# A change to a kernel

A Trainium2 kernel in raw Bass. Each change is traced through the code before it is run; then its result is given, and at the end why.

## The inputs

From the reference program:

~~~python
kernel_name = 'mk_seq_postln_d1_jaxref_r8_e421c1'
~~~

The reference program's inputs, by name, type and shape:

~~~text
L0_attn_x: float32 [4, 256, 512]
L0_attn_wq: float32 [512, 512]
L0_attn_wk: float32 [512, 512]
L0_attn_wv: float32 [512, 512]
L0_attn_wo: float32 [512, 512]
L0_ffn_w_gate: float32 [1376, 512]
L0_ffn_w_up: float32 [1376, 512]
L0_ffn_w_down: float32 [512, 1376]
~~~

## The kernel

This version passes the check below. Parts that the changes do not touch are left out, as marked.

~~~python
import concourse.bass as bass
from concourse import mybir
from contextlib import ExitStack
F32 = mybir.dt.float32
F32R = mybir.dt.float32r
BF16 = mybir.dt.bfloat16
ALU = mybir.AluOpType
ACT = mybir.ActivationFunctionType
P = 128
B, T, C, H, D = 4, 256, 512, 32, 16
INTER = 1376
NI = -(-INTER // P)
NT = T // P
NTT = B * NT
NC = C // P
SW = 3 * P
BIG = 1.0e30
HUGE = 3.0e38
SLOT = 8 * D
SROWS = 6 * D
QPAIR = 2
OCT = 8
PAIRS = H // QPAIR
OCTS = H // OCT
NP = B * PAIRS
NO = B * OCTS
NQ = NP // 2
MROWS = SROWS + 2 * OCT
Q_AT = (slice(0, 3), slice(3, 6, 2), slice(4, 5))
K_AT = (slice(2, 5), slice(1, 6, 4), slice(0, 1))
PIECE1, PIECE2 = 2, 5
QUARTER = 0.25
TO_HALVES = 2.0 ** 23 - 512
TO_WHOLES = 1024 - QUARTER
FROM_WHOLES = -(2.0 ** 23 + 512)
EPS = 1e-5
HALF = 512
NHALF = B * T // HALF
K_ID = 0
K_MASK = K_ID + P
K_ROT = K_MASK + 2 * P
K_HALF = K_ROT + 4 * NT
NK = K_HALF + 1
LAG_ST, LAG_PV, LAG_M = 7, 10, 5
STEPS = NP + LAG_PV - 1
R_PTS = 8
DENSE = [("proj", m, 0, (0, 1, 4, 5, 0, 1)[m], -1, 0) for m in range(6)] + [("proj", 4 + t, 1, 2 + t, -1, 0) for t in range(NT)]
TURN = []
for b in range(B):
    g = b * PAIRS
    if b:
        DENSE += [("outp", 1, b - 2, 1, g, 2)] if b > 1 else []
    if b + 1 < B:
        DENSE += [("proj", m, b + 1, m % 2, g + 1 + 2 * m, 2) for m in range(6 if b else 4)]
    else:
        DENSE += [("yt", 0, 0, 0, g, 1), ("yt", 1, 0, 1, g + 2, 1), ("yt", 2, 0, 0, g + 3, 1), ("yt", 3, 0, 1, g + 5, 1)]
        DENSE += [("gate", 0, 0, 0, g + 7, 2), ("up", 0, 0, 1, g + 9, 2), ("gate", 1, 0, 0, g + 11, 2), ("up", 1, 0, 1, g + 12, 2)]
    if b:
        DENSE += [("outp", 0, b - 1, 0, g + 14, 2)]
        TURN += [(kind, n, b - 1, g + at) for kind, n, at in (("back", 0, 1), ("back", 1, 3), ("chan", 0, 5), ("back", 2, 9), ("back", 3, 11), ("chan", 1, 13))]
DENSE += [("outp", 1, B - 2, 1, NP, 2), ("yt", 4, 0, 0, NP + 4, 1), ("yt", 5, 0, 1, NP + 5, 1),
          ("outp", 0, B - 1, 0, STEPS, 0), ("outp", 1, B - 1, 1, STEPS, 0), ("yt", 6, 0, 0, STEPS, 0), ("yt", 7, 0, 1, STEPS, 0)]
TURN += [("back", 0, B - 1, NP + 1), ("back", 1, B - 1, NP + 3), ("chan", 0, B - 1, NP + 5),
         ("back", 2, B - 1, STEPS), ("back", 3, B - 1, STEPS), ("chan", 1, B - 1, STEPS)]
GU_STEPS = (3 * PAIRS - 1, 3 * PAIRS + 1, 3 * PAIRS + 8, 3 * PAIRS + 12)
EARLY = 2
def chunks(item):
    return NC if item[0] in ("proj", "outp", "gate", "up") else 1
def ended(g):
    return [i for i in DENSE if i[5] and i[4] + i[5] - 1 == g]
def turned(g):
    return [i for i in TURN if i[3] == g]
UNITS = [(0, c, 1) for c in range(NC)] + [(w, c, 2) for w in (1, 2, 3) for c in range(0, NC, 2)]
def layer(nc, xT, x, wqkvo, wgu, wd, consts, out):
    ctx = ExitStack()
    with ctx:
        def sb(name, shape, dt, where=ctx):
            return where.enter_context(nc.sbuf_tensor(name, shape, dt))
        K = sb("K", [P, NK], F32)
        ident = K[:, K_ID:K_ID + P]
        Y03 = sb("Y03", [P, 4 * C], F32)
        XH, XR, XL = [None] * 2, [None] * 2, [None] * 2
# ... lines 83 to 90 left out
        def y_tile(t):
            return (Y03, Y47)[t // 4][:, (t % 4) * C:(t % 4 + 1) * C]
        ph1 = ctx.enter_context(ExitStack())
        WQH = sb("WQH", [P, 3, NC, C], F32R, ph1)
        WQL = sb("WQL", [P, 3, NC, C], F32R, ph1)
        XH[0] = sb("XH0", [P, NC, T], F32R, ph1)
        with ExitStack() as phx:
            XR[0] = sb("XR0", [P, NC, T], F32, phx)
        XL[0] = sb("XL0", [P, NC, T], F32R, ph1)
        T1 = sb("T1", [P, 2, C], F32, ph1)
        RQ = sb("RQ", [P, 4, C], F32, ph1)
        QS = sb("QS", [P, 2, NT, H // 2 * P], BF16, ph1)
        QT = [sb(f"QT{o}", [P, 2, OCT, T], BF16, ph1) for o in range(OCTS)]
        with ExitStack() as ph0:
            w_raw = sb("w_raw", [P, 4, NC, C], F32, ph0)
        PTS = sb("PTS", [P, R_PTS, SW], F32, ph1)
        OT = sb("OT", [P, H // 4, T], F32, ph1)
        ON = sb("ON", [P, NT, C], F32, ph1)
        OH = sb("OH", [P, NC, T], F32R, ph1)
        OL = sb("OL", [P, NC, T], F32R, ph1)
        V = sb("V", [P, 2, NT, H, 32], F32, ph1)
        WOH = sb("WOH", [P, NC, C], F32R, ph1)
        WOL = sb("WOL", [P, NC, C], F32R, ph1)
        RES = sb("RES", [P, NT, C], F32, ph1)
        MT = sb("MT", [P, 2, T], BF16, ph1)
        MP = sb("MP", [P, 2, NT, 2, OCT], BF16, ph1)
        nb = sb("nb", [P, 2, NT, OCT], F32, ph1)
        identb = sb("identb", [P, NT, P], BF16, ph1)
        maskb = sb("maskb", [P, NT, P], BF16, ph1)
        SM = sb("SM", [P, 2, SW], BF16, ph1)
# ... lines 121 to 132 left out
        NS = 4
        GH = sb("GH", [P, NS, 2 * NC * P], F32R)
        GL = sb("GL", [P, NS, 2 * NC * P], F32R)
        gu_raw = sb("gu_raw", [P, 2, 2 * NC * P], F32)
        YH = [sb("YH0", [P, NC, HALF], F32R)]
        YL = [sb("YL0", [P, NC, HALF], F32R)]
# ... lines 139 to 147 left out
        IQ = sb("IQ", [P, NI * B * T], F32R)
        DH = sb("DH", [P, NI, C], F32R)
        DL = sb("DL", [P, NI, C], F32R)
        bank = [ctx.enter_context(nc.psum_tensor(f"bank{i}", [P, 512], F32)) for i in range(4)]
        s_pair = ctx.enter_context(nc.psum_tensor("s_pair", [P, 2, 512], F32))
        st_pair = ctx.enter_context(nc.psum_tensor("st_pair", [P, 2, 512], F32))
        bank += [s_pair[:, 0, :], s_pair[:, 1, :], st_pair[:, 0, :], st_pair[:, 1, :]]
        bAV, bTR = bank[2], bank[3]
# ... lines 156 to 162 left out
        S = {n: ctx.enter_context(nc.semaphore("s_" + n)) for n in names}
        block = ctx.enter_context(nc.Block())
        def wait(eng, name, value):
            if not (isinstance(value, int) and value <= 0):
                eng.wait_ge(S[name], value)
        def slots(n, m, half, at):
            a, t = divmod(m, NT)
            return QS[:, a, t, :].rearrange("p (h k d) -> p h k d", k=8, d=D)[:, :, at, :]
        def rotated(m, half):
            heads = slice(half * (H // 2), (half + 1) * (H // 2))
            return RQ[:, m, :].rearrange("p (h o d) -> p h o d", o=1, d=D)[:, heads, :, :]
        @block.sync
        def _(sp):
            def load_xt(b):
                wait(sp, "proj", (b - 1) * 4)
                wait(sp, "vals", (b - 1) * NT)
                sp.dma_start(XR[b % 2][:, :, :], xT[b].rearrange("(c p) t -> p c t", p=P)).then_inc(S[f"xt_in{b % 2}"], 16)
            def load_xn(b):
                wait(sp, "y_out", b * NT)
                sp.dma_start(RES[:, :, :], x[b].rearrange("(t p) c -> p t c", p=P)).then_inc(S["xn_in"], 16)
            def stacks(k):
                b, o = divmod(k, OCTS)
                wait(sp, "stt", 4 * (k - OCTS) + 4)
                for a in range(2):
                    for t in range(NT):
                        sp.wait_ge(S["lo"], b * 8 + (o // 2) * 4 + a * NT + t + 1)
                        sp.dma_start_transpose(QT[o][:, a, :, t * P:(t + 1) * P],
                                               QS[:, a, t, (o % 2) * OCT * P:(o % 2 + 1) * OCT * P]).then_inc(S[f"stk{o}"], 16)
            def load_gu(i, slot):
                sp.wait_ge(S["vals"], NT * B)
                wait(sp, "gu_lo", i - 1)
                sp.dma_start(gu_raw[:, slot, :], wgu[bass.ds(i, 1)].rearrange("o p n -> p (o n)")).then_inc(S[f"gu_in{slot}"], 16)
            def load_wd(i, slot):
                wait(sp, "wd_lo", i - 1)
                sp.dma_start(wd_raw[:, slot, :], wd[bass.ds(i, 1)].rearrange("o p n -> p (o n)")).then_inc(S[f"wd_in{slot}"], 16)
            for c in range(NC):
                sp.dma_start(XR[0][:, c, :], xT[0, c * P:(c + 1) * P]).then_inc(S[f"x_in{c}"], 16)
            for u in range(NC, len(UNITS)):
                w, c, n = UNITS[u]
                sp.dma_start(w_raw[:, w, c:c + n, :], wqkvo[w, c * P:(c + n) * P].rearrange("(c p) n -> p c n", p=P)).then_inc(S[f"w_in{u}"], 16)
                if u == NC + 1:
                    sp.dma_start(K[:, :], consts).then_inc(S["k_in"], 16)
            load_xt(1)
            load_xn(0)
            for k in range(NO):
                stacks(k)
                if k == 1:
                    load_xt(2)
                if k == 6:
                    load_xt(3)
                if k == 11:
                    load_xn(1)
                if k == 12:
                    load_gu(0, 0)
                    load_gu(1, 1)
# ... lines 218 to 221 left out
            for i in range(OCTS):
                sp.wait_ge(S[f"stk{i}"], 64 * B)
            load_wd(0, 0)
            load_wd(1, 1)
# ... lines 226 to 237 left out
            for t in range(NTT):
                sp.wait_ge(S["z_out"], t + 1)
                sp.dma_start(out[t * P:(t + 1) * P, :], o[:, t % 2, :]).then_inc(S[f"stored{t % 2}"], 16)
            for r in range(2):
                sp.wait_ge(S[f"stored{r}"], 16 * NTT // 2)
        @block.gpsimd
        def _(pool):
# ... lines 245 to 248 left out
            def split_gu(i, raw, slot):
                pool.wait_ge(S["gu_hi"], i + 1)
                nc.gpsimd.tensor_tensor(GL[:, slot, :], gu_raw[:, raw, :], GH[:, slot, :].bitcast(F32), ALU.subtract).then_inc(S["gu_lo"], 1)
            def split_wd(i, slot):
                pool.wait_ge(S["wd_hi"], i + 1)
                at = bass.ds(i, 1)
                nc.gpsimd.tensor_tensor(DL[:, at, :].rearrange("p o n -> p (o n)"), wd_raw[:, slot, :],
                                        DH[:, at, :].rearrange("p o n -> p (o n)").bitcast(F32), ALU.subtract).then_inc(S["wd_lo"], 1)
            def x_lo(n):
                pool.wait_ge(S["xh"], n)
                nc.gpsimd.tensor_tensor(XL[n % 2][:, :, :], XR[n % 2][:, :, :], XH[n % 2][:, :, :].bitcast(F32), ALU.subtract).then_inc(S["xl"], 1)
            def rest(n, half, m):
                pool.wait_ge(S["hi"], n * 8 + half * 4 + m + 1)
                nc.gpsimd.tensor_tensor(rotated(m, half), rotated(m, half), slots(n, m, half, slice(PIECE1, PIECE1 + 1)), ALU.subtract).then_inc(S["rest"], 1)
            def rstd(n, t):
                pool.wait_ge(S["ln_var"], n * NT + t + 1)
                nc.gpsimd.tensor_tensor(mv[:, t, 3:4], mv[:, t, 2:3], K[:, K_HALF:K_HALF + 1], ALU.pow).then_inc(S["ln_rstd"], 1)
# ... lines 266 to 301 left out
        def _(act):
            def w_hi(u):
                w, c, n = UNITS[u]
                act.wait_ge(S[f"w_in{u}"], 16)
                nc.scalar.activation(WQH[:, w, c:c + n, :] if w < 3 else WOH[:, c:c + n, :], w_raw[:, w, c:c + n, :], ACT.Copy).then_inc(S["w_hi"], 1)
            def x_hi_first(c):
                act.wait_ge(S[f"x_in{c}"], 16)
                nc.scalar.activation(XH[0][:, c, :], XR[0][:, c, :], ACT.Copy).then_inc(S["xh0"], 1)
            def x_hi(n):
                act.wait_ge(S[f"xt_in{n % 2}"], (n + 1) // 2 * 16)
                wait(act, "proj", (n - 1) * 4)
                wait(act, "vals", (n - 1) * NT)
                nc.scalar.activation(XH[n % 2][:, :, :], XR[n % 2][:, :, :], ACT.Copy).then_inc(S["xh"], 1)
            def sine(n, m, at):
                a, t = divmod(m, NT)
                act.wait_ge(S["proj"], n * 4 + m + 1)
                wait(act, "rope", n * 4 + m - 1)
                sin = K[:, K_ROT + 4 * t + 2 * a + 1:K_ROT + 4 * t + 2 * a + 2]
                nc.scalar.activation(T1[:, m % 2, :], bank[at][:, :], ACT.Copy, scale=sin).then_inc(S["t1"], 1)
            def values(n, t, at):
                act.wait_ge(S["vals"], n * NT + t + 1)
                wait(act, "pv", (n - 1) * (H // 4))
                act.wait_ge(S["v_init"], 4)
                nc.scalar.activation(V[:, n % 2, t, :, 0:D], bank[at][:, :].rearrange("p (h d) -> p h d", d=D), ACT.Copy).then_inc(S["v_sb"], 1)
            def first_piece(n, half, m):
                act.wait_ge(S["rope"], n * 4 + m + 1)
                for i in range(2):
                    wait(act, f"stk{i}" if half else f"stk{2 + i}", 64 * (n + half))
                at = (Q_AT, K_AT)[m // NT][0]
                nc.scalar.activation(slots(n, m, half, at), rotated(m, half).broadcast_to((P, H // 2, 3, D)), ACT.Copy).then_inc(S["hi"], 1)
            def second_piece(n, half, m):
                act.wait_ge(S["rest"], n * 8 + half * 4 + m + 1)
                at = (Q_AT, K_AT)[m // NT][1]
                nc.scalar.activation(slots(n, m, half, at), rotated(m, half).broadcast_to((P, H // 2, 2, D)), ACT.Copy).then_inc(S["mid"], 1)
            def max_out(g):
                act.wait_ge(S["mt_t"], g + 1)
                wait(act, f"mq{g % 2}", 16 * (g // 2))
                nc.scalar.activation(MT[0:2 * OCT, g % 2, :], bAV[0:2 * OCT, T:T + P].bitcast(BF16), ACT.Copy).then_inc(S["mt_c"], 1)
                act.wait_ge(S["mt_c"], g + 1)
                act.dma_start(QT[g % OCTS][SROWS:MROWS, 0, :, :],
                              MT[0:2 * OCT, g % 2, :].rearrange("p (o t) -> p o t", o=1).broadcast_to((2 * OCT, OCT, T))).then_inc(S[f"mq{g % 2}"], 16)
            def exps(p):
                act.wait_ge(S["stt"], p + 1)
                wait(act, "pv", (2 * p - R_PTS) // 4 + 1)
                u = 2 * p % R_PTS
                nc.scalar.activation(PTS[:, u:u + 2, :], st_pair[:, :, 0:SW], ACT.Exp, scale=-1.0).then_inc(S["pr"], 1)
            def pv_out(q):
                act.wait_ge(S["pv"], q + 1)
                n, g = divmod(q, H // 4)
                wait(act, "ob", n * 4 - (NT if g < H // 8 else 0))
                nc.scalar.activation(OT[:, g, :], bAV[:, 0:T], ACT.Copy).then_inc(S["ot"], 1)
            def chan_hi(n, k):
                act.wait_ge(S["oT"], n * 2 + k + 1)
                wait(act, "yp", n * NT)
                nc.scalar.activation(OH[:, 2 * k:2 * k + 2, :], bTR[:, :].rearrange("p (c t) -> p c t", c=2), ACT.Copy).then_inc(S["oh"], 1)
            def y_hi(t, at):
                half, r = divmod(t, NTT // NHALF)
                act.wait_ge(S["yt"], t + 1)
                nc.scalar.activation(YH[half][:, :, r * P:(r + 1) * P], bank[at][:, :].rearrange("p (c t) -> p c t", c=NC), ACT.Copy).then_inc(S["yh"], 1)
            def evacuate(item):
                kind, n, b, at = item[:4]
# ... lines 363 to 368 left out
                elif kind == "gate":
                    act.wait_ge(S["g_mm"], n + 1)
                    act.wait_ge(S["lo"], 8 * B)
                    nc.scalar.activation(f_sil[:, n, :], bank[at][:, :], ACT.Copy).then_inc(S["gu_out"], 1)
                elif kind == "up":
                    act.wait_ge(S["u_mm"], n + 1)
                    for i in range(OCTS):
                        act.wait_ge(S[f"stk{i}"], 64 * B)
                    nc.scalar.activation(f_v[:, n, :], bank[at][:, :], ACT.Copy).then_inc(S["gu_out"], 1)
            def split_gu(i, raw, slot, used):
                act.wait_ge(S[f"gu_in{raw}"], (i - raw) * 8 + 16)
                wait(act, "u_mm", used)
                nc.scalar.activation(GH[:, slot, :], gu_raw[:, raw, :], ACT.Copy).then_inc(S["gu_hi"], 1)
            def split_wd(i, slot):
                act.wait_ge(S[f"wd_in{slot}"], (i - slot) * 8 + 16)
                nc.scalar.activation(DH[:, bass.ds(i, 1), :].rearrange("p o n -> p (o n)"), wd_raw[:, slot, :], ACT.Copy).then_inc(S["wd_hi"], 1)
            for c in range(NC):
                act.dma_start(w_raw[:, 0, c, :], wqkvo[0, c * P:(c + 1) * P]).then_inc(S[f"w_in{c}"], 16)
# ... lines 387 to 392 left out
            for name, dst, at in (("ident", identb, K_ID), ("mask", maskb, K_MASK + P)):
                twice = K[:, at:at + P].rearrange("p (o k) -> p o k", o=1).broadcast_to((P, NT, P))
                nc.scalar.activation(dst[:, :, :], twice, ACT.Copy).then_inc(S[name], 1)
            sine(0, 0, DENSE[0][3])
            w_hi(6)
# ... lines 398 to 416 left out
            for g in range(STEPS):
                b, s = divmod(g, PAIRS)
                if LAG_M <= g <= NP + 1 and (g - LAG_M) % 4 == 0:
                    max_out((g - LAG_M) // 4)
                if LAG_ST <= g < NP + LAG_ST:
                    exps(g - LAG_ST)
                if g >= LAG_PV and g % 2 == 0:
                    pv_out((g - LAG_PV) // 2)
                if b < B:
                    for m in {1: [0], 2: [1], 3: [2], 4: [3]}.get(s, []):
                        first_piece(b, 1, m)
                        if m:
                            second_piece(b, 1, m - 1)
                    if s == 4:
# ... lines 431 to 448 left out
            def silu(n, slot):
                src = f_sil[:, slot, :] if isinstance(n, int) and n < EARLY else bG[slot][:, :]
                act.wait_ge(S["g_mm"], n + 1)
                if isinstance(n, int) and n < EARLY:
                    act.wait_ge(S["gu_out"], 2 * n + 1)
                elif isinstance(n, int) and n < 4:
                    act.wait_ge(S["uv"], n - 1)
                nc.scalar.activation(f_sil[:, slot, :], src, ACT.Silu, scale=1.0 / 128).then_inc(S["sil"], 1)
            def magnitude_and_sign(n):
                act.wait_ge(S["f_clip"], n + 1)
                nc.scalar.activation(f_a[:, :], f_c[:, :], ACT.Abs).then_inc(S["f_abs"], 1)
                nc.scalar.activation(f_s[:, :], f_c[:, :], ACT.Sign).then_inc(S["f_sgn"], 1)
# ... lines 461 to 494 left out
            for t in range(NTT):
                r = t % 2
                act.wait_ge(S["dn"], t + 1)
                if t >= 2:
                    act.wait_ge(S["o_clip"], t - 1)
                nc.scalar.activation(d_sb[:, r, :], bD[r][:, :], ACT.Copy, scale=128.0).then_inc(S["d_out"], 1)
                act.wait_ge(S["o_clip"], t + 1)
                nc.scalar.activation(d_a[:, r, :], d_c[:, r, :], ACT.Abs).then_inc(S["o_abs"], 1)
                nc.scalar.activation(d_s[:, r, :], d_c[:, r, :], ACT.Sign).then_inc(S["o_sgn"], 1)
        @block.vector
        def _(dve):
            def w_lo(u):
                w, c, n = UNITS[u]
                dve.wait_ge(S["w_hi"], u + 1)
                c = slice(c, c + n)
                hi, lo = (WQH[:, w, c, :], WQL[:, w, c, :]) if w < 3 else (WOH[:, c, :], WOL[:, c, :])
                nc.vector.tensor_tensor(lo, w_raw[:, w, c, :], hi.bitcast(F32), ALU.subtract).then_inc(S["w_lo"], 1)
            def rotate(n, m, at):
                a, t = divmod(m, NT)
                dve.wait_ge(S["t1"], n * 4 + m + 1)
                wait(dve, "lo", (n - 1) * 8 + 4 + m + 1)
                cos = K[:, K_ROT + 4 * t + 2 * a:K_ROT + 4 * t + 2 * a + 1]
                src = bank[at][:, :].rearrange("p (h e d) -> p h e d", e=2, d=D // 2)
                sn = T1[:, m % 2, :].rearrange("p (h e d) -> p h e d", e=2, d=D // 2)
                dst = RQ[:, m, :].rearrange("p (h e d) -> p h e d", e=2, d=D // 2)
                nc.vector.scalar_tensor_tensor(out=dst[:, :, 0, :], in0=src[:, :, 0, :], scalar=cos, in1=sn[:, :, 1, :],
                                               op0=ALU.mult, op1=ALU.subtract)
                nc.vector.scalar_tensor_tensor(out=dst[:, :, 1, :], in0=src[:, :, 1, :], scalar=cos, in1=sn[:, :, 0, :],
                                               op0=ALU.mult, op1=ALU.add).then_inc(S["rope"], 1)
            def third_piece(n, half, m):
                dve.wait_ge(S["mid"], n * 8 + half * 4 + m + 1)
                at = (Q_AT, K_AT)[m // NT][2]
                nc.vector.tensor_tensor(slots(n, m, half, at), rotated(m, half), slots(n, m, half, slice(PIECE2, PIECE2 + 1)), ALU.subtract).then_inc(S["lo"], 1)
            def maximum(p):
                dve.wait_ge(S["sc"], p + 1)
                g, u = divmod(2 * p, OCT)
                if u == 0:
                    wait(dve, "mp", g - 1)
                for half in range(2):
                    for t, cols in ((0, slice(0, P)), (1, slice(P, SW))):
                        above = K[:, K_MASK + P:K_MASK + 2 * P] if t == 0 else K[:, K_MASK:K_MASK + 2 * P]
                        last = nc.vector.tensor_tensor_reduce(out=SM[:, half, cols], in0=s_pair[:, half, cols], in1=above, scale=1.0, scalar=HUGE,
                                                              op0=ALU.add, op1=ALU.min, accum_out=nb[:, g % 2, t, u + half:u + half + 1])
                last.then_inc(S["mx"], 1)
            def max_pieces(g):
                dve.wait_ge(S["mx"], 4 * g + 4)
                wait(dve, "mt_t", g - 1)
                r = g % 2
                nc.vector.tensor_scalar(MP[:, r, :, 0, :], nb[:, r, :, :], -1.0, None, ALU.mult).then_inc(S["mp0"], 1)
                dve.wait_ge(S["mp0"], g + 1)
                nc.vector.scalar_tensor_tensor(out=MP[:, r, :, 1, :], in0=nb[:, r, :, :], scalar=-1.0, in1=MP[:, r, :, 0, :],
                                               op0=ALU.mult, op1=ALU.subtract).then_inc(S["mp"], 1)
            def normalise(n, u):
                half, t = divmod(u, NT)
                dve.wait_ge(S["ob"], n * 4 + u + 1)
                src = bTR[:, :].rearrange("p (h d) -> p h d", d=32)
                r = rden[:, u, :].rearrange("p (h o) -> p h o", o=1)
                nc.vector.reciprocal(r, src[:, :, D:D + 1]).then_inc(S["rd"], 1)
                wait(dve, "oT", n * 2)
                dve.wait_ge(S["rd"], n * 4 + u + 1)
                nc.vector.tensor_tensor(ON[:, t, half * (C // 2):(half + 1) * (C // 2)].rearrange("p (h d) -> p h d", d=D),
                                        src[:, :, 0:D], r.broadcast_to((P, H // 2, D)), ALU.mult).then_inc(S["on"], 1)
            def chan_lo(n, k):
                dve.wait_ge(S["oh"], n * 2 + k + 1)
                nc.vector.tensor_tensor(OL[:, 2 * k:2 * k + 2, :], bTR[:, :].rearrange("p (c t) -> p c t", c=2),
                                        OH[:, 2 * k:2 * k + 2, :].bitcast(F32), ALU.subtract).then_inc(S["ol"], 1)
            def residual(n, t, at):
                dve.wait_ge(S["xn_in"], n * 16 + 16)
                dve.wait_ge(S["yp"], n * NT + t + 1)
                nc.vector.tensor_tensor(RES[:, t, :], bank[at][:, :], RES[:, t, :], ALU.add).then_inc(S["res"], 1)
                dve.wait_ge(S["res"], n * NT + t + 1)
                nc.vector.bn_stats(st[:, t, :], RES[:, t, :]).then_inc(S["ln_dve"], 1)
                dve.wait_ge(S["ln_dve"], n * 2 * NT + 2 * t + 1)
                nc.vector.bn_aggr(mv[:, t, 0:2], st[:, t, :]).then_inc(S["ln_dve"], 1)
                dve.wait_ge(S["ln_dve"], n * 2 * NT + 2 * t + 2)
                nc.vector.tensor_scalar(mv[:, t, 2:3], mv[:, t, 1:2], EPS, None, ALU.add).then_inc(S["ln_var"], 1)
            def layernorm(n, t):
                dve.wait_ge(S["ln_rstd"], n * NT + t + 1)
                nc.vector.tensor_scalar(y_tile(n * NT + t), RES[:, t, :], mv[:, t, 0:1], mv[:, t, 3:4],
                                        ALU.subtract, ALU.mult).then_inc(S["y_out"], 1)
            def y_lo(t, at):
                half, r = divmod(t, NTT // NHALF)
                dve.wait_ge(S["yh"], t + 1)
                nc.vector.tensor_tensor(YL[half][:, :, r * P:(r + 1) * P], bank[at][:, :].rearrange("p (c t) -> p c t", c=NC),
                                        YH[half][:, :, r * P:(r + 1) * P].bitcast(F32), ALU.subtract).then_inc(S["yl"], 1)
            def use(item):
                kind, n, b, at = item[:4]
                if kind == "proj" and n < 4:
                    rotate(b, n, at)
                elif kind == "back":
                    normalise(b, n)
                elif kind == "chan":
                    chan_lo(b, n)
                elif kind == "outp":
                    residual(b, n, at)
                elif kind == "yt":
                    y_lo(n, at)
# ... lines 592 to 636 left out
            def silu_up(n, slot, v):
                early = isinstance(n, int) and n < EARLY
                dve.wait_ge(S["sil"], n + 1)
                dve.wait_ge(S["gu_out" if early else "u_mm"], 2 * n + 2 if early else n + 1)
                nc.vector.tensor_tensor(f_v[:, v, :], f_sil[:, slot, :], f_v[:, v, :] if early else bU[slot][:, :], ALU.mult).then_inc(S["uv"], 1)
            def whole(src, halves, wholes, sem, count):
                nc.vector.tensor_scalar(halves, src, -QUARTER, TO_HALVES, ALU.add, ALU.add).then_inc(S[sem], 1)
                dve.wait_ge(S[sem], count + 1)
                nc.vector.tensor_scalar(wholes, halves, TO_WHOLES, FROM_WHOLES, ALU.add, ALU.add).then_inc(S[sem], 1)
                dve.wait_ge(S[sem], count + 2)
            def truncate(n, at, v):
                dve.wait_ge(S["uv"], n + 1)
                nc.vector.tensor_scalar(f_c[:, :], f_v[:, v, :], -128.0, 127.0, ALU.max, ALU.min).then_inc(S["f_clip"], 1)
                dve.wait_ge(S["f_abs"], n + 1)
                whole(f_a[:, :], f_n[:, 0, :], f_n[:, 1, :], "f_whole", n * 2)
                dve.wait_ge(S["f_sgn"], n + 1)
                nc.vector.tensor_tensor(IQ[:, bass.ds(at, HALF)], f_n[:, 1, :], f_s[:, :], ALU.mult).then_inc(S["iq"], 1)
# ... lines 654 to 681 left out
            def clip(t):
                dve.wait_ge(S["d_out"], t + 1)
                nc.vector.tensor_scalar(d_c[:, t % 2, :], d_sb[:, t % 2, :], -128.0, 127.0, ALU.max, ALU.min).then_inc(S["o_clip"], 1)
            def second_layernorm(t):
                r = t % 2
                dve.wait_ge(S["z_rstd"], t + 1)
                if t >= 2:
                    dve.wait_ge(S[f"stored{r}"], 16 * (t // 2))
                nc.vector.tensor_scalar(o[:, r, :], z[:, r, :], mz[:, r, 0:1], mz[:, r, 3:4], ALU.subtract, ALU.mult).then_inc(S["z_out"], 1)
# ... lines 691 to 709 left out
        def _(pe):
            def product(dst, c, ah, al, bh, bl):
                nc.tensor.matmul(dst, ah, bh, start=(c == 0), stop=False)
                nc.tensor.matmul(dst, ah, bl, start=False, stop=False)
                return nc.tensor.matmul(dst, al, bh, start=False, stop=(c == NC - 1))
            def wait_read(item):
                name, n, b = item[:3]
                sem, count = {"proj": ("rope", 4 * b + n + 1) if n < 4 else ("v_sb", NT * b + n - 3), "outp": ("res", NT * b + n + 1),
                              "yt": ("yl", n + 1), "gate": ("gu_out", 2 * n + 1), "up": ("gu_out", 2 * n + 2),
                              "back": ("on", 4 * b + n + 1), "chan": ("ol", 2 * b + n + 1)}[name]
                pe.wait_ge(S[sem], count)
            def bank_free(item):
                before = [i for i in DENSE[:DENSE.index(item)] if i[3] == item[3]]
                if before:
                    wait_read(before[-1])
            def turn_free(item):
                if TURN.index(item):
                    wait_read(TURN[TURN.index(item) - 1])
            def weights_by_y(dst, slot, k, c, half):
                wh, wl = (m[:, slot, :].rearrange("p (k c n) -> p k c n", k=2, c=NC) for m in (GH, GL))
                return product(dst[:, :], c, wh[:, k, c, :], wl[:, k, c, :], YH[half][:, c, :], YL[half][:, c, :])
            def strips(dst, slot, k, which):
                for c in which:
                    last = weights_by_y(dst, slot, k, c, 0)
                return last
            def dense(item, c):
# ... lines 736 to 739 left out
                if what == "proj":
# ... lines 741 to 745 left out
                    elif c == 0:
                        pe.wait_ge(S["xl"], m - 1)
                    pe.wait_ge(S["w_lo"], c + 1 if w == 0 else NC + 2 * (w - 1) + c // 2 + 1)
                    tok = slice(t * P, (t + 1) * P)
                    last = product(dst[:, :], c, XH[m % 2][:, c, tok], XL[m % 2][:, c, tok], WQH[:, w, c, :], WQL[:, w, c, :])
                    done = "proj" if w < 2 else "vals"
                elif what == "outp":
                    if c == 0:
                        pe.wait_ge(S["w_lo"], NC + 6)
                        pe.wait_ge(S["ol"], m * 2 + 2)
                    tok = slice(n * P, (n + 1) * P)
                    last = product(dst[:, :], c, OH[:, c, tok], OL[:, c, tok], WOH[:, c, :], WOL[:, c, :])
# ... lines 758 to 768 left out
                    done = "yt"
                if c == chunks(item) - 1:
                    last.then_inc(S[done], 1)
            def turn(item):
                what, n, m, _ = item
                turn_free(item)
                if what == "back":
                    half, t = divmod(n, NT)
                    groups = H // 8
                    pe.wait_ge(S["ot"], m * 2 * groups + (half + 1) * groups)
                    for g in range(groups):
                        last = nc.tensor.transpose(bTR[:, g * P:(g + 1) * P], OT[:, half * groups + g, t * P:(t + 1) * P], ident)
                    last.then_inc(S["ob"], 1)
                else:
                    pe.wait_ge(S["on"], m * 4 + 2 * (n + 1))
                    for i in range(2):
                        for t in range(NT):
                            last = nc.tensor.transpose(bTR[:, i * T + t * P:i * T + (t + 1) * P],
                                                       ON[:, t, (2 * n + i) * P:(2 * n + i + 1) * P], ident)
                    last.then_inc(S["oT"], 1)
            def maxima(g):
                pe.wait_ge(S["mp"], g + 1)
                if g == 0:
                    pe.wait_ge(S["v_sb"], 2 * NT)
                wait(pe, "ot", (4 * g + LAG_M - 1 - LAG_PV) // 2 + 1)
                for t in range(NT):
                    last = nc.tensor.transpose(bAV[0:2 * OCT, T + t * P // 2:T + (t + 1) * P // 2].bitcast(BF16),
                                               MP[:, g % 2, t, :, :].rearrange("p k h -> p (k h)"), identb[:, 0, :])
                last.then_inc(S["mt_t"], 1)
            def scores(p):
                b, j = divmod(p, PAIRS)
                o = j // 4
                if j % 4 == 0:
                    pe.wait_ge(S[f"stk{o}"], 64 * (b + 1))
                wait(pe, "mx", p)
                for half in range(2):
                    q = QT[o][0:SROWS, 0, (2 * j + half) % OCT, :]
                    k = QT[o][0:SROWS, 1, (2 * j + half) % OCT, :]
                    to = s_pair[:, half, :]
                    nc.tensor.matmul(to[:, 0:P], q[:, 0:P], k[:, 0:P], start=True, stop=True)
                    last = nc.tensor.matmul(to[:, P:SW], q[:, P:T], k[:, 0:T], start=True, stop=True)
                last.then_inc(S["sc"], 1)
            def shifted(p):
                b, j = divmod(p, PAIRS)
                g = p // 4
                if p % 4 == 0:
                    pe.wait_ge(S[f"mq{g % 2}"], 16 * (g // 2 + 1))
                wait(pe, "pr", p)
                for half in range(2):
                    q = QT[g % OCTS][0:MROWS, 0, (2 * j + half) % OCT, :]
                    k = QT[g % OCTS][0:MROWS, 1, (2 * j + half) % OCT, :]
                    to = st_pair[:, half, :]
                    nc.tensor.matmul(to[:, 0:T], maskb[:, 0, :], identb[:, :, :], start=True, stop=False)
                    nc.tensor.matmul(to[:, P:T], k[:, P:T], q[:, P:T], start=False, stop=False)
                    nc.tensor.matmul(to[:, 0:P], k[:, 0:P], q[:, 0:P], start=False, stop=True)
                    last = nc.tensor.matmul(to[:, T:SW], k[:, 0:P], q[:, P:T], start=True, stop=True)
                last.then_inc(S["stt"], 1)
            def pv(q):
                b, g = divmod(q, H // 4)
                wait(pe, "ot", q)
                wait(pe, "mt_c", min((2 * q + LAG_PV - LAG_M) // 4 + 1, NO))
                pe.wait_ge(S["pr"], 2 * q + 2)
                if g == 0:
                    pe.wait_ge(S["v_sb"], b * NT + NT)
                for key, to, blocks in ((0, slice(0, T), slice(0, 3, 2)), (1, slice(P, T), slice(1, 2))):
                    for r in range(4):
                        h = 4 * g + r
                        probs = PTS[:, h % R_PTS, :].rearrange("p (k q) -> p k q", q=P)[:, blocks, :]
                        last = nc.tensor.matmul(bAV[32 * r:32 * r + 32, to], V[:, b % 2, key, h, :], probs,
                                                start=(key == 0), stop=(key == 1))
                last.then_inc(S["pv"], 1)
            def gate(n, i, slot, half, bank):
                pe.wait_ge(S["gu_lo"], i + 1)
                if not (isinstance(n, int) and n < 4):
                    pe.wait_ge(S["sil"], n - 1)
                for c in range(NC):
                    last = weights_by_y(bG[bank], slot, 0, c, half)
                last.then_inc(S["g_mm"], 1)
            def up(n, slot, half, bank):
                if not (isinstance(n, int) and n < 4):
                    pe.wait_ge(S["uv"], n - 1)
                for c in range(NC):
                    last = weights_by_y(bU[bank], slot, 1, c, half)
                last.then_inc(S["u_mm"], 1)
            pe.wait_ge(S["v_init"], 2)
            for n in (16, 8):
# ... lines 855 to 864 left out
            for at in (2, 3):
                wait_read(DENSE[at])
            for g in range(STEPS):
                if g < NP:
                    scores(g)
                if LAG_M <= g <= NP + 1 and (g - LAG_M) % 4 == 0:
                    maxima((g - LAG_M) // 4)
                if LAG_ST <= g < NP + LAG_ST:
                    shifted(g - LAG_ST)
                if g >= LAG_PV and g % 2 == 0:
                    pv((g - LAG_PV) // 2)
                for item in DENSE:
                    k, n = g - item[4], item[5]
                    if item[4] >= 0 and 0 <= k < n:
                        for c in range(chunks(item) * k // n, chunks(item) * (k + 1) // n):
                            dense(item, c)
                for item in turned(g):
                    turn(item)
                if g == NP + 2:
                    pe.wait_ge(S["mx"], NP)
                    gate(2, 2, 2, 0, 0)
                if g == NP + LAG_ST:
# ... lines 887 to 889 left out
            turn(TURN[-3])
            pe.wait_ge(S["pr"], NP)
            strips(bU[0], 2, 1, (0, 1))
            turn(TURN[-2])
# ... lines 894 to 914 left out
            for t in range(NTT):
                wait(pe, "d_out", t - 1)
                for i in range(NI):
                    if t == 0 and i == 0:
# ... lines 919 to 927 left out
                    last = nc.tensor.matmul(bD[t % 2][:, :], a, DL[:, i, :], start=False, stop=(i == NI - 1))
                last.then_inc(S["dn"], 1)
def kernel(**inputs):
    import numpy as np
    import concourse.bacc as bacc
    from concourse.bass_utils import run_bass_kernel_spmd
    def pairs_apart(w):
        return w.reshape(H, D // 2, 2, C).transpose(0, 2, 1, 3).reshape(C, C)
    def padded(w):
        return np.concatenate([w, np.zeros((NI * P - INTER, C), w.dtype)])
# ... lines 938 to 953 left out
    for name, v in (("xT", xs.transpose(0, 2, 1)), ("x", xs), ("wqkvo", wqkvo), ("wgu", gu), ("wd", wd), ("consts", k)):
        v = np.ascontiguousarray(v)
        arrays[name] = v
        args.append(nc.dram_tensor(name, v.shape, mybir.dt.from_np(v.dtype), kind="ExternalInput").ap())
    args.append(nc.dram_tensor("out", (B * T, C), F32, kind="ExternalOutput").ap())
# ... lines 959 to 962 left out
~~~

## The check

Each version is built for the chip and then run in the instruction-level simulator with its race detector on. The run must end, and the outputs must be finite and agree with the reference within bounds. A version can fail by a data race, a semaphore race, a deadlock, NaN or inf, wrong values, a read of memory that it has not written, or a refusal by the build. The simulator fills memory that was never written with NaN and refuses most reads of bytes that still belong to an earlier tile.

## Change 1, to the kernel above

~~~diff
--- before.py
+++ after.py
@@ -24,7 +24,6 @@
 OCTS = H // OCT
 NP = B * PAIRS
 NO = B * OCTS
-NQ = NP // 2
 MROWS = SROWS + 2 * OCT
 Q_AT = (slice(0, 3), slice(3, 6, 2), slice(4, 5))
 K_AT = (slice(2, 5), slice(1, 6, 4), slice(0, 1))
@@ -41,10 +40,11 @@
 K_ROT = K_MASK + 2 * P
 K_HALF = K_ROT + 4 * NT
 NK = K_HALF + 1
-LAG_ST, LAG_PV, LAG_M = 7, 10, 5
-STEPS = NP + LAG_PV - 1
-R_PTS = 8
+LAG_ST, LAG_PV, LAG_M = 7, 11, 5
+STEPS = NP + LAG_PV - 3
+R_PTS = 10
 DENSE = [("proj", m, 0, (0, 1, 4, 5, 0, 1)[m], -1, 0) for m in range(6)] + [("proj", 4 + t, 1, 2 + t, -1, 0) for t in range(NT)]
+OUT_STEPS = (("back", 0, 1), ("back", 1, 3), ("chan", 0, 5), ("back", 2, 9), ("back", 3, 11), ("chan", 1, 13))
 TURN = []
 for b in range(B):
     g = b * PAIRS
@@ -57,10 +57,12 @@
         DENSE += [("gate", 0, 0, 0, g + 7, 2), ("up", 0, 0, 1, g + 9, 2), ("gate", 1, 0, 0, g + 11, 2), ("up", 1, 0, 1, g + 12, 2)]
     if b:
         DENSE += [("outp", 0, b - 1, 0, g + 14, 2)]
-        TURN += [(kind, n, b - 1, g + at) for kind, n, at in (("back", 0, 1), ("back", 1, 3), ("chan", 0, 5), ("back", 2, 9), ("back", 3, 11), ("chan", 1, 13))]
+    for at in range(PAIRS):
+        TURN += [("max", 0, (g + at - LAG_M) // 4, g + at)] if g + at >= LAG_M and at % 4 == LAG_M % 4 else []
+        TURN += [(kind, n, b - 1, g + at) for kind, n, t in OUT_STEPS if b and t == at]
 DENSE += [("outp", 1, B - 2, 1, NP, 2), ("yt", 4, 0, 0, NP + 4, 1), ("yt", 5, 0, 1, NP + 5, 1),
           ("outp", 0, B - 1, 0, STEPS, 0), ("outp", 1, B - 1, 1, STEPS, 0), ("yt", 6, 0, 0, STEPS, 0), ("yt", 7, 0, 1, STEPS, 0)]
-TURN += [("back", 0, B - 1, NP + 1), ("back", 1, B - 1, NP + 3), ("chan", 0, B - 1, NP + 5),
+TURN += [("max", 0, NO - 1, NP + 1), ("back", 0, B - 1, NP + 1), ("back", 1, B - 1, NP + 3), ("chan", 0, B - 1, NP + 5),
          ("back", 2, B - 1, STEPS), ("back", 3, B - 1, STEPS), ("chan", 1, B - 1, STEPS)]
 GU_STEPS = (3 * PAIRS - 1, 3 * PAIRS + 1, 3 * PAIRS + 8, 3 * PAIRS + 12)
 EARLY = 2
@@ -69,7 +71,7 @@
 def ended(g):
     return [i for i in DENSE if i[5] and i[4] + i[5] - 1 == g]
 def turned(g):
-    return [i for i in TURN if i[3] == g]
+    return [i for i in TURN if i[3] == g and i[0] != "max"]
 UNITS = [(0, c, 1) for c in range(NC)] + [(w, c, 2) for w in (1, 2, 3) for c in range(0, NC, 2)]
 def layer(nc, xT, x, wqkvo, wgu, wd, consts, out):
     ctx = ExitStack()
@@ -97,7 +99,7 @@
         with ExitStack() as phx:
             XR[0] = sb("XR0", [P, NC, T], F32, phx)
         XL[0] = sb("XL0", [P, NC, T], F32R, ph1)
-        T1 = sb("T1", [P, 2, C], F32, ph1)
+        T1 = sb("T1", [P, C], F32, ph1)
         RQ = sb("RQ", [P, 4, C], F32, ph1)
         QS = sb("QS", [P, 2, NT, H // 2 * P], BF16, ph1)
         QT = [sb(f"QT{o}", [P, 2, OCT, T], BF16, ph1) for o in range(OCTS)]
@@ -168,6 +170,8 @@
         def slots(n, m, half, at):
             a, t = divmod(m, NT)
             return QS[:, a, t, :].rearrange("p (h k d) -> p h k d", k=8, d=D)[:, :, at, :]
+        def sine_part(n, m):
+            return ON[:, 0, :] if n == 0 and m % 2 else T1[:, :]
         def rotated(m, half):
             heads = slice(half * (H // 2), (half + 1) * (H // 2))
             return RQ[:, m, :].rearrange("p (h o d) -> p h o d", o=1, d=D)[:, heads, :, :]
@@ -315,12 +319,12 @@
             def sine(n, m, at):
                 a, t = divmod(m, NT)
                 act.wait_ge(S["proj"], n * 4 + m + 1)
-                wait(act, "rope", n * 4 + m - 1)
+                wait(act, "rope", n * 4 + m - (0 if n else 1))
                 sin = K[:, K_ROT + 4 * t + 2 * a + 1:K_ROT + 4 * t + 2 * a + 2]
-                nc.scalar.activation(T1[:, m % 2, :], bank[at][:, :], ACT.Copy, scale=sin).then_inc(S["t1"], 1)
+                nc.scalar.activation(sine_part(n, m), bank[at][:, :], ACT.Copy, scale=sin).then_inc(S["t1"], 1)
             def values(n, t, at):
                 act.wait_ge(S["vals"], n * NT + t + 1)
-                wait(act, "pv", (n - 1) * (H // 4))
+                wait(act, "pv", (n - 1) * OCTS)
                 act.wait_ge(S["v_init"], 4)
                 nc.scalar.activation(V[:, n % 2, t, :, 0:D], bank[at][:, :].rearrange("p (h d) -> p h d", d=D), ACT.Copy).then_inc(S["v_sb"], 1)
             def first_piece(n, half, m):
@@ -336,20 +340,20 @@
             def max_out(g):
                 act.wait_ge(S["mt_t"], g + 1)
                 wait(act, f"mq{g % 2}", 16 * (g // 2))
-                nc.scalar.activation(MT[0:2 * OCT, g % 2, :], bAV[0:2 * OCT, T:T + P].bitcast(BF16), ACT.Copy).then_inc(S["mt_c"], 1)
+                nc.scalar.activation(MT[0:2 * OCT, g % 2, :], bTR[0:2 * OCT, 0:P].bitcast(BF16), ACT.Copy).then_inc(S["mt_c"], 1)
                 act.wait_ge(S["mt_c"], g + 1)
                 act.dma_start(QT[g % OCTS][SROWS:MROWS, 0, :, :],
                               MT[0:2 * OCT, g % 2, :].rearrange("p (o t) -> p o t", o=1).broadcast_to((2 * OCT, OCT, T))).then_inc(S[f"mq{g % 2}"], 16)
             def exps(p):
                 act.wait_ge(S["stt"], p + 1)
-                wait(act, "pv", (2 * p - R_PTS) // 4 + 1)
+                wait(act, "pv", (p - R_PTS // 2) // 4 + 1)
                 u = 2 * p % R_PTS
                 nc.scalar.activation(PTS[:, u:u + 2, :], st_pair[:, :, 0:SW], ACT.Exp, scale=-1.0).then_inc(S["pr"], 1)
-            def pv_out(q):
-                act.wait_ge(S["pv"], q + 1)
-                n, g = divmod(q, H // 4)
-                wait(act, "ob", n * 4 - (NT if g < H // 8 else 0))
-                nc.scalar.activation(OT[:, g, :], bAV[:, 0:T], ACT.Copy).then_inc(S["ot"], 1)
+            def pv_out(o):
+                act.wait_ge(S["pv"], o + 1)
+                n, g = divmod(o, OCTS)
+                wait(act, "ob", n * 4 - (NT if g < OCTS // 2 else 0))
+                nc.scalar.activation(OT[:, 2 * g:2 * g + 2, :], bAV[:, :].rearrange("p (g t) -> p g t", g=2), ACT.Copy).then_inc(S["ot"], 1)
             def chan_hi(n, k):
                 act.wait_ge(S["oT"], n * 2 + k + 1)
                 wait(act, "yp", n * NT)
@@ -420,8 +424,8 @@
                     max_out((g - LAG_M) // 4)
                 if LAG_ST <= g < NP + LAG_ST:
                     exps(g - LAG_ST)
-                if g >= LAG_PV and g % 2 == 0:
-                    pv_out((g - LAG_PV) // 2)
+                if g >= LAG_PV and (g - LAG_PV) % 4 == 0:
+                    pv_out((g - LAG_PV) // 4)
                 if b < B:
                     for m in {1: [0], 2: [1], 3: [2], 4: [3]}.get(s, []):
                         first_piece(b, 1, m)
@@ -515,7 +519,7 @@
                 wait(dve, "lo", (n - 1) * 8 + 4 + m + 1)
                 cos = K[:, K_ROT + 4 * t + 2 * a:K_ROT + 4 * t + 2 * a + 1]
                 src = bank[at][:, :].rearrange("p (h e d) -> p h e d", e=2, d=D // 2)
-                sn = T1[:, m % 2, :].rearrange("p (h e d) -> p h e d", e=2, d=D // 2)
+                sn = sine_part(n, m).rearrange("p (h e d) -> p h e d", e=2, d=D // 2)
                 dst = RQ[:, m, :].rearrange("p (h e d) -> p h e d", e=2, d=D // 2)
                 nc.vector.scalar_tensor_tensor(out=dst[:, :, 0, :], in0=src[:, :, 0, :], scalar=cos, in1=sn[:, :, 1, :],
                                                op0=ALU.mult, op1=ALU.subtract)
@@ -716,7 +720,7 @@
                 name, n, b = item[:3]
                 sem, count = {"proj": ("rope", 4 * b + n + 1) if n < 4 else ("v_sb", NT * b + n - 3), "outp": ("res", NT * b + n + 1),
                               "yt": ("yl", n + 1), "gate": ("gu_out", 2 * n + 1), "up": ("gu_out", 2 * n + 2),
-                              "back": ("on", 4 * b + n + 1), "chan": ("ol", 2 * b + n + 1)}[name]
+                              "max": ("mt_c", b + 1), "back": ("on", 4 * b + n + 1), "chan": ("ol", 2 * b + n + 1)}[name]
                 pe.wait_ge(S[sem], count)
             def bank_free(item):
                 before = [i for i in DENSE[:DENSE.index(item)] if i[3] == item[3]]
@@ -772,10 +776,18 @@
             def turn(item):
                 what, n, m, _ = item
                 turn_free(item)
-                if what == "back":
+                if what == "max":
+                    pe.wait_ge(S["mp"], m + 1)
+                    if m == 0:
+                        pe.wait_ge(S["v_sb"], 2 * NT)
+                    for t in range(NT):
+                        last = nc.tensor.transpose(bTR[0:2 * OCT, t * P // 2:(t + 1) * P // 2].bitcast(BF16),
+                                                   MP[:, m % 2, t, :, :].rearrange("p k h -> p (k h)"), identb[:, 0, :])
+                    last.then_inc(S["mt_t"], 1)
+                elif what == "back":
                     half, t = divmod(n, NT)
                     groups = H // 8
-                    pe.wait_ge(S["ot"], m * 2 * groups + (half + 1) * groups)
+                    pe.wait_ge(S["ot"], m * OCTS + (half + 1) * OCTS // 2)
                     for g in range(groups):
                         last = nc.tensor.transpose(bTR[:, g * P:(g + 1) * P], OT[:, half * groups + g, t * P:(t + 1) * P], ident)
                     last.then_inc(S["ob"], 1)
@@ -786,15 +798,6 @@
                             last = nc.tensor.transpose(bTR[:, i * T + t * P:i * T + (t + 1) * P],
                                                        ON[:, t, (2 * n + i) * P:(2 * n + i + 1) * P], ident)
                     last.then_inc(S["oT"], 1)
-            def maxima(g):
-                pe.wait_ge(S["mp"], g + 1)
-                if g == 0:
-                    pe.wait_ge(S["v_sb"], 2 * NT)
-                wait(pe, "ot", (4 * g + LAG_M - 1 - LAG_PV) // 2 + 1)
-                for t in range(NT):
-                    last = nc.tensor.transpose(bAV[0:2 * OCT, T + t * P // 2:T + (t + 1) * P // 2].bitcast(BF16),
-                                               MP[:, g % 2, t, :, :].rearrange("p k h -> p (k h)"), identb[:, 0, :])
-                last.then_inc(S["mt_t"], 1)
             def scores(p):
                 b, j = divmod(p, PAIRS)
                 o = j // 4
@@ -823,19 +826,19 @@
                     nc.tensor.matmul(to[:, 0:P], k[:, 0:P], q[:, 0:P], start=False, stop=True)
                     last = nc.tensor.matmul(to[:, T:SW], k[:, 0:P], q[:, P:T], start=True, stop=True)
                 last.then_inc(S["stt"], 1)
-            def pv(q):
-                b, g = divmod(q, H // 4)
-                wait(pe, "ot", q)
-                wait(pe, "mt_c", min((2 * q + LAG_PV - LAG_M) // 4 + 1, NO))
-                pe.wait_ge(S["pr"], 2 * q + 2)
+            def pv(o):
+                b, g = divmod(o, OCTS)
+                wait(pe, "ot", o)
+                pe.wait_ge(S["pr"], 4 * o + 4)
                 if g == 0:
                     pe.wait_ge(S["v_sb"], b * NT + NT)
-                for key, to, blocks in ((0, slice(0, T), slice(0, 3, 2)), (1, slice(P, T), slice(1, 2))):
-                    for r in range(4):
-                        h = 4 * g + r
-                        probs = PTS[:, h % R_PTS, :].rearrange("p (k q) -> p k q", q=P)[:, blocks, :]
-                        last = nc.tensor.matmul(bAV[32 * r:32 * r + 32, to], V[:, b % 2, key, h, :], probs,
-                                                start=(key == 0), stop=(key == 1))
+                for quad in range(2):
+                    for key, at, n, blocks in ((0, 0, T, slice(0, 3, 2)), (1, P, P, slice(1, 2))):
+                        for r in range(4):
+                            h = OCT * g + 4 * quad + r
+                            probs = PTS[:, (b * H + h) % R_PTS, :].rearrange("p (k q) -> p k q", q=P)[:, blocks, :]
+                            last = nc.tensor.matmul(bAV[32 * r:32 * r + 32, quad * T + at:quad * T + at + n], V[:, b % 2, key, h, :], probs,
+                                                    start=(key == 0), stop=(key == 1))
                 last.then_inc(S["pv"], 1)
             def gate(n, i, slot, half, bank):
                 pe.wait_ge(S["gu_lo"], i + 1)
@@ -868,11 +871,11 @@
                 if g < NP:
                     scores(g)
                 if LAG_M <= g <= NP + 1 and (g - LAG_M) % 4 == 0:
-                    maxima((g - LAG_M) // 4)
+                    turn([i for i in TURN if i[0] == "max" and i[3] == g][0])
                 if LAG_ST <= g < NP + LAG_ST:
                     shifted(g - LAG_ST)
-                if g >= LAG_PV and g % 2 == 0:
-                    pv((g - LAG_PV) // 2)
+                if g >= LAG_PV and (g - LAG_PV) % 4 == 0:
+                    pv((g - LAG_PV) // 4)
                 for item in DENSE:
                     k, n = g - item[4], item[5]
                     if item[4] >= 0 and 0 <= k < n:
~~~

### Trace

1. The diff in order, with P=128, B=4, PAIRS=16, OCTS=4, NP=64, NO=16.
   - Constants: NQ dropped, LAG_PV 10→11, STEPS 73→72, R_PTS 8→10 (PTS grows).
   - TURN: "max" entries join the bTR chain, and `turned` filters them out.
   - T1 goes from two rows to one. `sine_part` uses ON[:,0,:] for image 0 with odd m. The `rope` wait in `sine` changes.
   - `values` waits on `pv` in octs.
   - `max_out` reads bTR (bank 3) instead of bAV (bank 2).
   - `exps`, `pv_out`: one `pv` or `ot` increment per 8 heads, over the whole of bAV.
   - PE: `wait_read` gains "max", `turn` absorbs `maxima`, `pv` handles two quads, and the step loop fires every fourth step.

2. Steps. `pv` fires at g=11,15,…,71, so o=0..15; `range(72)` includes 71. `shifted` ends at g=70, and the g==71 branch `g == NP + LAG_ST` is still reached. `max` index 0 is at step 5, index 3 at 17, index 14 at 61, and index 15 at 65 from the appended entry. `[i for i in TURN if i[0] == "max" and i[3] == g][0]` therefore always finds one entry. TURN[-3] and TURN[-2] are still backs 2 and 3. No printed line uses NQ.

3. PTS ring. Does `exps(p)` overwrite a slot still being read? Slot 2p%10 was last held by pair p-5, read by pv((p-5)//4), and the wait is `(p - R_PTS // 2) // 4 + 1`. For p=5 that is pv≥1, issued by PE at step 11 ahead of shifted(5) at 12. For p=63 it is 15, and pv(14) is at step 67 against exps(63) at step 70. The reader's index `(b * H + h) % R_PTS` matches the writer's 2p+half because 2p = 32b+2j. `pr` ≥ 4o+4 covers heads 8o..8o+7. No cycle, no overwrite.

4. bAV accumulation. Quad 0 writes columns 0..255 with start, then 128..255 without. Quad 1 starts on 256..511, clearing the bits of the whole bank in that quadrant. The Trainium skill's PSUM page says such a start clears bits and not data, and quad 0 has by then finished both keys. Quad 1's key 1 adds to columns 384..511, whose bits its own key 0 set. The values hold.

5. bAV and OT hand-over. `pv` waits `ot` ≥ o, so the previous evacuation is complete. Did the deleted `mt_c` wait also protect bank 2 from the read by values(1,0)? max 0 waits `v_sb` ≥ 4 earlier on the same PE queue, so that protection remains. `pv_out(4n)` needs `ob` 4n-2, which is backs 0 and 1 of image n-1 at steps 16n+1 and 16n+3, while pv_out(4n) is at 16n+11. Back 0 needs `ot` 4m+2 from step 16m+15 and runs at 16m+17. `values(n)` needs pv ≥ 4(n-1), the octs of images 0..n-2 that used V[n%2].

6. bTR sharing. In `wait_read`, item[2] of a "max" is its index, so `("mt_c", b + 1)` is the right count. At step 17, max 3 waits max 2's `mt_c`, and back 0 waits max 3's; `max_out` comes first in ACT's step 17. At step 25 max 5 waits `ol` of chan 0, issued at 21. Every two successive turns on bank 3 are chained by `turn_free`; the first turn's write follows `v_sb` ≥ 4, so values(1,1) has been read out. The bf16 transpose writes 128 contiguous elements from an even start, so each pair is an aligned word. DVE's step order is left out, but inside the step loop each awaited `back` or `chan` turn is at an earlier PE step.

7. T1 as one row. For n>0, `rope` ≥ 4n+m means the preceding rotate is over. For n=0, m=2 waits rope 1 (the m=0 reader of T1) and m=3 waits rope 2 (the m=1 reader of ON). The counts fit the two alternating buffers themselves.

8. Who else owns ON's bytes while image 0 is projected? `with ExitStack() as ph0:` closes immediately after w_raw, so PTS and what follows are placed from w_raw's base. w_raw takes 4·4·512·4 = 32768 bytes per partition. Before the change PTS 12288 + OT 8192 + ON 4096 + OH 4096 + OL 4096 = 32768 exactly, with V beginning just beyond. So the overlay was intended for buffers first used after the weights are split.
   - Now PTS is 15360, OT ends at 23552, and ON[:,0,:] occupies 23552..25600.
   - In w_raw, w=2 is 16384..24576 and w=3 is 24576..32768, with 2048 bytes per chunk. ON[:,0,:] overlies the second half of chunk 3 of w=2 (unit 7) and the first half of chunk 0 of w=3 (unit 8).

9. Is `sine(0,1)` ordered after the last access to units 7 and 8? Those bytes are written by SP's `dma_start(w_raw[:, w, c:c + n, :] …)` with `w_in7`/`w_in8`, read by ACT in `w_hi(7)`, `w_hi(8)`, and read by DVE in `w_lo` at `nc.vector.tensor_tensor(lo, w_raw[:, w, c, :], …)`.
   - `sine(0,1)` waits `proj` ≥ 2 and `wait(act, "rope", 0)`, which is skipped for a value ≤ 0.
   - `proj` reaching 2 means PE finished two projections with w=0. Its wait is `S["w_lo"], c + 1 if w == 0`, so `w_lo` ≥ 4 only. Units 7 and 8 need `w_lo` ≥ 9.
   - The printed prologue has `sine(0, 0, …)` followed by `w_hi(6)`, so units 7 and 8 are still raw when sine(0,0) has been issued. The rest of that prologue is left out.

10. Could ACT's hidden order close it? Even with w_hi(7) and w_hi(8) placed before sine(0,1), the DVE reads in `w_lo(7)` and `w_lo(8)` follow those instructions on another engine, and no printed wait of ACT names `w_lo`. With them placed after, ACT writes over bytes that the weight DMA may still be filling, and WQ or WO chunks are damaged. For m=3, `proj` ≥ 4 implies `w_lo` ≥ 6, and `rope` ≥ 2 adds the first two rotates and the DVE work placed before them. Whether DVE placed w_lo(8) before rotate(0,1) is unseen; it would order m=3 but not m=1. The reverse hazard also stands: the DMA of unit 8 may land between sine(0,1) and rotate(0,1). The engines run independently and synchronise only by semaphores, as the Trainium skill's architecture page states.

11. Space: PTS +3072 and T1 -2048 make a net +1024 bytes in ph1. Part lies over w_raw and the total cannot be formed. V moves up, away from w_raw.

12. Weighing: pv, max and PTS renumbering all close. The remaining fault is the ACT write of ON[:,0,:] in image 0's prologue over w_raw units 7 and 8, unordered by any printed wait against the DMA fill and the DVE reads. Only an unseen wait could save it. The race detector is expected to meet this before any value is compared, so the forecast is a data race in SBUF.

Verdict before the run: it fails with a data race (chance of passing: 13 in 100).

### Result

The version read memory that it had not written, or went out of bounds.

~~~text
RuntimeError: Attempt to read data for sbuf tensor w_raw (id: 26) accessed memory that's potentially conflicting with
  - ON (line 80, 
~~~

## Trying a fix

Steps 8 to 10 found this fault: the read of `w_raw` meets bytes owned by `ON`, written by `sine(0, 1)` or `sine(0, 3)`. The message is cut inside its entry for `ON`. The odd sine parts need bytes whose weight chunks are finished at `proj` 2.

~~~diff
--- before.py
+++ after.py
@@ -172,5 +172,5 @@
             return QS[:, a, t, :].rearrange("p (h k d) -> p h k d", k=8, d=D)[:, :, at, :]
         def sine_part(n, m):
-            return ON[:, 0, :] if n == 0 and m % 2 else T1[:, :]
+            return PTS[:, :, :].rearrange("p u w -> p (u w)")[:, 0:C] if n == 0 and m % 2 else T1[:, :]
         def rotated(m, half):
             heads = slice(half * (H // 2), (half + 1) * (H // 2))
~~~

The first 2048 bytes of `PTS` lie over `w_raw` chunk 0 of w=0. `proj` 2 implies `w_lo` 4, so its fill and both reads are over. `rope` 2 guards the reuse for m=3, and `exps(0)` follows all four rotates through `lo`, `stk0` and `scores`. No space or wait count changes. Ownership tracked by whole tensor, or a left-out line that still counts `pv` or `ot` the old way, could still fail it. Chance of passing: 77 in 100.

The patched version passed the check.

The run confirms that the overlay of `ON[:, 0, :]` on `w_raw` was the fault and that `PTS` bytes are free in time; the patched version was not run on a chip. The patch cures the fault. It adds no wait, gives up no part of the change and keeps `T1` at one row. The doubts in the forecast, ownership by whole tensor and left-out counts of `pv` or `ot`, did not come true.

## Why change 1 failed

The rule that decides the case is the check's own: the simulator refuses most reads of bytes that belong to another tile. Writing ON claims its bytes, and the next `w_raw` read of them is refused; likely that read is in `w_hi` or `w_lo` of unit 7 or 8. The order of these calls around `sine(0, 1)` and `sine(0, 3)` is in lines left out of the print, so the exact read cannot be named. Before the change the sines went to the two rows of `T1`, placed before `w_raw`. A chip is harmed too, since the bytes are the same: on that order weights are overwritten (not run).

The trace in hindsight. Step 12 went wrong. Steps 8 to 10 had the cause, but step 12 chose "a data race in SBUF" because "The race detector is expected to meet this before any value is compared". That compared the race detector with the value check alone. The check's text also says that the simulator "refuses most reads of bytes that still belong to an earlier tile", and this overlay involves two differently named tensors on one range. Asking which checker goes by the tensor that the bytes belong to would have pointed to that refusal.

Step 10 weighed damaged weights and a late DMA, and never the ownership of the bytes. The numbers of steps 8 and 9 recount correctly. The patched version still overlays `w_raw`, but on bytes whose last reads are awaited: the count in step 9, `w_lo` ≥ 4 at `proj` ≥ 2, already showed that all of w=0 is finished there.

To carry over. When a change gives an early writer a buffer from a region that a closed `ExitStack` has freed, compute its byte range and check that the fill and the last reads of the earlier tensor are awaited there. If they are not, a read of the earlier tensor that runs after the new write can meet the simulator's refusal, which here came in place of a race report.
